# A change to a kernel

A Trainium2 kernel in Tile for eight cores. Each change is traced through the code before it is run; then its result is given, and at the end why.

## The inputs

From the reference program:

~~~python
kernel_name = 'mk_seq_preln_d1_jaxref_r4_c894bc'
~~~

The reference program's inputs, by name, type and shape, before any split over the cores:

~~~text
L0_attn_x: bfloat16 [4, 2048, 256]
L0_attn_wq: bfloat16 [256, 256]
L0_attn_bq: bfloat16 [256]
L0_attn_wk: bfloat16 [256, 256]
L0_attn_bk: bfloat16 [256]
L0_attn_wv: bfloat16 [256, 256]
L0_attn_bv: bfloat16 [256]
L0_attn_wo: bfloat16 [256, 256]
L0_attn_bo: bfloat16 [256]
L0_ffn_Wg: bfloat16 [8, 256, 256]
L0_ffn_Wu: bfloat16 [8, 256, 256]
L0_ffn_Wd: bfloat16 [8, 256, 256]
L0_ffn_Wr: bfloat16 [256, 8]
L0_ffn_temperature: bfloat16 [1]
~~~

## The kernel

This version passes the check below.

~~~python
from concourse import bass, mybir
F32 = mybir.dt.float32
BF16 = mybir.dt.bfloat16
I32 = mybir.dt.int32
ALU = mybir.AluOpType
ACTF = mybir.ActivationFunctionType
ENG = mybir.EngineType
GOLDEN_CENTER = 0.36787944117144233
GOLDEN_LOWER = 0.5 - 0.28768207245178085
GOLDEN_UPPER = 0.5
def input_shard_spec():
    return {"L0_attn_x": (("core_a", "core_b"), None, None)}
MANUAL = {ENG.PE, ENG.DVE, ENG.Activation, ENG.Pool}
class Kern:
    CHUNKS = ((0, 256), (256, 256), (512, 256), (768, 128), (896, 128))
    WARM = 10
    KEEP = 800
    SPILL = 5
    LAG = 2
    def __init__(self, tc, ins, outs):
        self.tc, self.nc = tc, tc.nc
        self.ins, self.out = ins, outs[0]
        self.qa, self.qb, self.due = [], [], []
        self.cols, self.gu = 0, 0
        self.late, self.tiny, self.qd, self.scalers, self.downs = [], [], [], [], 0
    def setup(self):
        nc, tc, ins = self.nc, self.tc, self.ins
        cp = self.const
        x = ins["L0_attn_x"]
        g = nc.gpsimd
        self.pid = nc.partition_id()
        self.par = self.pid % 2
        def load(name, shape, src, eng=None):
            t = cp.tile(shape, BF16, name=name)
            (eng or nc.sync).dma_start(out=t[:], in_=src)
            return t
        w2 = lambda n: ins["L0_attn_" + n][:, :].rearrange("(k p) n -> p k n", p=128)
        row = lambda n: ins["L0_attn_" + n][:].rearrange("(o n) -> o n", o=1)
        xin = lambda c: x[0, 512 * c:512 * (c + 1), :].rearrange("(j p) d -> p j d", p=128)
        xs0 = cp.tile([128, 4, 256], BF16, name="x0")
        for h, e in ((0, nc.sync), (1, nc.scalar)):
            e.dma_start(out=xs0[:, 2 * h:2 * h + 2, :], in_=xin(0)[:, 2 * h:2 * h + 2, :])
        self.x_sb = [xs0]
        self.wraw, self.brow = {}, {}
        self.wraw["wk"] = load("wk", [128, 2, 256], w2("wk"), nc.scalar)
        self.wraw["wq"] = load("wq", [128, 2, 256], w2("wq"), nc.sync)
        self.brow["bk"] = load("bk", [1, 256], row("bk"))
        self.brow["bq"] = load("bq", [1, 256], row("bq"))
        self.wraw["wv"] = load("wv", [128, 2, 256], w2("wv"), nc.sync)
        self.bvb = load("bvb", [128, 256], ins["L0_attn_bv"][:].partition_broadcast(128))
        for c in (1, 2, 3):
            self.x_sb.append(load(f"x{c}", [128, 4, 256], xin(c)))
        self.bob = load("bob", [128, 256], ins["L0_attn_bo"][:].partition_broadcast(128))
        self.tb = load("tb", [128, 1], ins["L0_ffn_temperature"][:].partition_broadcast(128))
        self.xo = cp.tile([128, 8, 256], BF16, name="xo")
        for i in range(8):
            nc.sync.dma_start(out=self.xo[:, i, :], in_=x[0, bass.ds(self.par + 256 * i, 128, step=2), :])
        self.wo = load("wo", [128, 2, 256], w2("wo"))
        self.wr = load("wr", [128, 2, 8], ins["L0_ffn_Wr"][:, :].rearrange("(k p) n -> p k n", p=128))
        self.wg = cp.tile([128, 8, 2, 256], BF16, name="wg")
        self.wu = cp.tile([128, 8, 2, 256], BF16, name="wu")
        self.wd = cp.tile([128, 8, 2, 256], BF16, name="wd")
        for e2 in range(4):
            for t, n in ((self.wg, "Wg"), (self.wu, "Wu"), (self.wd, "Wd")):
                nc.sync.dma_start(out=t[:, 2 * e2:2 * e2 + 2, :, :],
                                  in_=ins["L0_ffn_" + n][2 * e2:2 * e2 + 2, :, :].rearrange("e (k p) n -> p e k n", p=128))
        self.ident = cp.tile([128, 128], BF16, name="ident")
        g.memset(self.ident[:], 1.0)
        g.affine_select(out=self.ident[:], in_=self.ident[:], compare_op=ALU.is_equal, fill=0.0,
                        base=0, pattern=[[-1, 128]], channel_multiplier=1)
        self.mhalf = cp.tile([128, 4], F32, name="mhalf")
        g.memset(self.mhalf[:], -0.5)
        one = cp.tile([1, 1], BF16, name="one")
        nc.vector.memset(one[:], 1.0)
        z = self.zero = cp.tile([128, 512], BF16, name="zero")
        nc.vector.memset(z[:].bitcast(I32), 0)
        w = self.psd.tile([128, 2, 256], F32, name="pd")
        for _ in range(self.WARM):
            self.mm(w[:].rearrange("p a b -> p (a b)"), self.ident[:], z[:], True, True)
        act = cp.tile([1, 1], F32, name="act")
        nc.scalar.activation(out=act[:], in_=one[:], func=ACTF.Exp)
        self.wpad, self.bias = {}, {}
        brow = {}
        for n in ("wk", "wq"):
            w = cp.tile([128, 2, 16, 32], BF16, name=n + "p")
            (nc.vector if n == "wk" else g).memset(w[:].bitcast(I32), 0)
            self.wpad[n] = w
        for n in ("bk", "bq"):
            b = cp.tile([1, 16, 32], BF16, name=n + "p")
            g.memset(b[:].bitcast(I32), 0)
            brow[n] = b
        for n in ("wk", "wq"):
            nc.scalar.copy(self.wpad[n][:, :, :, 0:16], self.wraw[n][:].rearrange("p k (h i) -> p k h i", i=16))
        pt = self.ps.tile([128, 512], F32, name="pbias", tag="gu")
        for m, n in enumerate(("bk", "bq")):
            nc.scalar.copy(brow[n][:, :, 0:16], self.brow[n][:].rearrange("p (h i) -> p h i", i=16))
            bf = brow[n][:].rearrange("p h i -> p (h i)")
            for q in range(4):
                nc.tensor.matmul(pt[:, 4 * m + q:4 * m + q + 1], bf[:, 128 * q:128 * (q + 1)], one[:], start=True, stop=True)
            for k in range(2):
                nc.tensor.matmul(pt[:, 8 + 2 * m + k:9 + 2 * m + k], self.brow[n][:, 128 * k:128 * (k + 1)], one[:], start=True, stop=True)
        bs = cp.tile([128, 12], F32, name="bs")
        nc.scalar.copy(bs[:], pt[:, 0:12])
        self.bias = {"bk": bs[:, 0:4], "bq": bs[:, 4:8], "uk": bs[:, 8:10], "uq": bs[:, 10:12]}
    def init_v(self, c):
        self.nc.gpsimd.memset(self.V[c][:].bitcast(I32)[:, :, :, 8:16], 0x3F803F80)
    def init_kq(self, c):
        for q in range(4):
            self.nc.gpsimd.memset(self.QT[q][c][:].bitcast(I32), 0)
            self.nc.gpsimd.memset(self.KT[q][c][:].bitcast(I32), 0)
    def setup_mask(self):
        nc, cp = self.nc, self.const
        g = nc.gpsimd
        it = cp.tile([128, 64], I32, name="it")
        g.iota(it[:], pattern=[[2, 64]], base=0, channel_multiplier=-1)
        two = cp.tile([128, 2], F32, name="two")
        g.memset(two[:, 0:1], 0.0)
        g.memset(two[:, 1:2], 1.0)
        parf = cp.tile([128, 1], F32, name="parf")
        g.tensor_copy(parf[:], two[:, bass.ds(nc.gpsimd.partition_id() % 2, 1)])
        itf = cp.tile([128, 64], F32, name="itf")
        g.tensor_copy(itf[:], it[:])
        self.mask = cp.tile([128, 1, 1, 64], BF16, name="mask")
        g.tensor_scalar(out=self.mask[:, 0, 0, :], in0=itf[:], scalar1=parf[:, 0:1], scalar2=0.0, op0=ALU.add, op1=ALU.is_ge)
    def bias_xo(self, i):
        self.nc.gpsimd.tensor_add(self.xo[:, i, :], self.xo[:, i, :], self.bob[:])
    def setup3(self):
        nc, cp = self.nc, self.const
        tf = cp.tile([128, 1], F32, name="tf")
        tb = self.tb
        nc.vector.tensor_copy(tf[:], tb[:])
        self.tinv = cp.tile([128, 1], F32, name="tinv")
        nc.vector.reciprocal(self.tinv[:], tf[:])
        nc.vector.tensor_scalar(out=self.tinv[:], in0=self.tinv[:], scalar1=0.5, scalar2=None, op0=ALU.mult)
    def ln_stats(self, src, n, name):
        nc, wp = self.nc, self.small
        st = wp.tile([128, n, 6], F32, name=name + "st")
        mv = wp.tile([128, n, 2], F32, name=name + "mv")
        for j in range(n):
            nc.vector.bn_stats(out=st[:, j, :], in_=src(j))
        for j in range(n):
            nc.vector.bn_aggr(out=mv[:, j, :], in_=st[:, j, :])
        v = wp.tile([128, n], F32, name=name + "v")
        nc.gpsimd.tensor_scalar(out=v[:], in0=mv[:, :, 1], scalar1=1.0, scalar2=1e-5, op0=ALU.mult, op1=ALU.add)
        r = wp.tile([128, n], F32, name=name + "r")
        nc.gpsimd.tensor_tensor(out=r[:], in0=v[:], in1=self.mhalf[:, 0:n], op=ALU.pow)
        return mv, r
    def mm(self, out, lhsT, rhs, start, stop, **kw):
        m = lhsT.shape[-1]
        for r in range(0, m, 32):
            self.nc.tensor.matmul(out[r:r + 32], lhsT[:, r:r + 32], rhs, start=start, stop=stop, **kw)
        self.cols += rhs.free_size()
    def tr(self, out, in_):
        for r in range(0, in_.shape[-1], 32):
            self.nc.tensor.transpose(out[r:r + 32], in_[:, r:r + 32], self.ident[:])
        self.cols += 128
    def ln_apply(self, src, dst, mv, r, n):
        for j in range(n):
            self.nc.vector.tensor_scalar(out=dst[:, j, :], in0=src(j), scalar1=mv[:, j, 0:1], scalar2=r[:, j:j + 1],
                                         op0=ALU.subtract, op1=ALU.mult)
    def proj0(self):
        nc = self.nc
        x = self.x_sb[0]
        xn = self.work.tile([128, 4, 256], BF16, name="xn")
        st = [self.ln_stats(lambda j: x[:, 2 * h + j, :], 2, "l1") for h in range(2)]
        pts = [self.ps.tile([128, 2, 256], BF16, name="ptr", tag="gu") for h in range(2)]
        for h in range(2):
            mv, r = st[h]
            self.ln_apply(lambda j: x[:, 2 * h + j, :], xn[:, 2 * h:2 * h + 2], mv, r, 2)
            for t in range(2):
                for k in range(2):
                    self.tr(pts[h][:, k, 128 * t:128 * (t + 1)], xn[:, 2 * h + t, 128 * k:128 * (k + 1)])
        nc.scalar.copy(self.xnT[0][:, :, 0:256], pts[0][:])
        nc.vector.tensor_copy(self.xnT[0][:, :, 256:512], pts[1][:])
        wk = self.wpad["wk"][:].rearrange("p k h i -> p k (h i)")
        wq = self.wpad["wq"][:].rearrange("p k h i -> p k (h i)")
        def kq_k(g, eng):
            pk = self.ps.tile([128, 512], F32, name="pk", tag="gu")
            for k in range(2):
                self.mm(pk, wk[:, k, 128 * g:128 * (g + 1)], self.xnT[0][:, k, :], k == 0, k == 1)
            if eng is nc.scalar:
                nc.scalar.activation(out=self.KT[g][0][:], in_=pk[:], func=ACTF.Identity, bias=self.bias["bk"][:, g:g + 1], scale=1.0)
            else:
                nc.vector.tensor_scalar(out=self.KT[g][0][:], in0=pk[:], scalar1=self.bias["bk"][:, g:g + 1], scalar2=None, op0=ALU.add)
        def kq_q(g):
            pq = self.ps.tile([128, 256], F32, name="pq", tag="gu")
            for k in range(2):
                nc.tensor.matmul(pq[:], wq[:, k, 128 * g:128 * (g + 1)], self.xnT[0][:, k, bass.ds(self.par, 256, step=2)], start=(k == 0), stop=(k == 1))
            nc.vector.tensor_scalar(out=self.QT[g][0][:], in0=pq[:], scalar1=self.bias["bq"][:, g:g + 1], scalar2=None, op0=ALU.add)
        kq_k(0, nc.scalar)
        kq_q(0)
        V = self.v_pieces(0)
        return [lambda: kq_k(1, nc.vector), lambda: kq_q(1), V[0], V[1],
                lambda: kq_k(2, nc.vector), lambda: kq_q(2), lambda: kq_k(3, nc.vector), lambda: kq_q(3)]
    def v_pieces(self, c):
        nc = self.nc
        def p_v(h):
            def f():
                pv = self.ps.tile([128, 2, 256], F32, name="pv", tag="gu")
                for jj in range(2):
                    j = 2 * h + jj
                    for k in range(2):
                        self.mm(pv[:, jj, :], self.xnT[c][:, k, 128 * j:128 * (j + 1)], self.wraw["wv"][:, k, :], k == 0, k == 1)
                nc.vector.tensor_tensor(out=self.V[c][:, 2 * h:2 * h + 2, :, 0:16], in0=pv[:].rearrange("p j (h i) -> p j h i", i=16),
                                        in1=self.bvb[:].rearrange("p (o h i) -> p o h i", o=1, i=16).to_broadcast([128, 2, 16, 16]), op=ALU.add)
            return f
        return [p_v(0), p_v(1)]
    def ln_pieces(self, c):
        x = self.x_sb[c]
        st = {}
        def p_st():
            st["mv"], st["r"] = self.ln_stats(lambda j: x[:, j, :], 4, "l1")
        def p_ln():
            self.xn[c] = self.work.tile([128, 4, 256], BF16, name="xn")
            self.ln_apply(lambda j: x[:, j, :], self.xn[c], st["mv"], st["r"], 4)
        return p_st, p_ln
    def proj_pieces(self, c):
        nc = self.nc
        def p_tr():
            xn = self.xn[c]
            pt = self.ps.tile([128, 2, 512], BF16, name="ptr", tag="gu")
            for j in range(4):
                for k in range(2):
                    self.tr(pt[:, k, 128 * j:128 * (j + 1)], xn[:, j, 128 * k:128 * (k + 1)])
            nc.vector.tensor_copy(self.xnT[c][:], pt[:])
        def spread(dst, src, h):
            for g in range(2):
                for r in range(4):
                    nc.sync.dma_start(out=dst[2 * h + g][c][32 * r:32 * r + 16, :], in_=src[64 * g + 16 * r:64 * g + 16 * r + 16, :])
        def p_k(h):
            def f():
                pk = self.ps.tile([128, 512], F32, name="pk", tag="gu")
                for k in range(2):
                    self.mm(pk, self.wraw["wk"][:, k, 128 * h:128 * (h + 1)], self.xnT[c][:, k, :], k == 0, k == 1)
                ku = self.work.tile([128, 512], BF16, name="ku")
                nc.vector.tensor_scalar(out=ku[:], in0=pk[:], scalar1=self.bias["uk"][:, h:h + 1], scalar2=None, op0=ALU.add)
                spread(self.KT, ku, h)
            return f
        def p_q(h):
            def f():
                pq = self.ps.tile([128, 256], F32, name="pq", tag="gu")
                for k in range(2):
                    nc.tensor.matmul(pq[:], self.wraw["wq"][:, k, 128 * h:128 * (h + 1)], self.xnT[c][:, k, bass.ds(self.par, 256, step=2)], start=(k == 0), stop=(k == 1))
                qu = self.work.tile([128, 256], BF16, name="qu")
                nc.vector.tensor_scalar(out=qu[:], in0=pq[:], scalar1=self.bias["uq"][:, h:h + 1], scalar2=None, op0=ALU.add)
                spread(self.QT, qu, h)
            return f
        return [p_tr, p_k(0), p_q(0), p_k(1), p_q(1)] + self.v_pieces(c)
    def pairs(self, q0, n):
        d = q0 // 64
        full = lambda js, col: [(j, 0, n, col + n * i) for i, j in enumerate(js)]
        if n == 256:
            res = [([(d + 3, 192, 64, 0), (d, 0, 256, 64)], 320, ((0, 2),)),
                   ([(d + 1, 64, 64, 0), (d + 2, 128, 128, 64), (d + 1, 128, 128, 192)], 320, ((0, 2),))]
            res[0] = (res[0][0][::-1],) + res[0][1:]
            rest = [(j, j + 1) for j in range(0, d, 2)]
        else:
            x = 2 if d % 4 == 2 else 1
            js = list(range(d))
            tail, js = js[d - x:], js[:d - x]
            res = [([(d, 0, 128, 64), (d + 1, 64, 64, 0)] + full(tail, 192), 192 + n * x, ((0, 2),))]
            rest, m = [], -(-len(js) // 4)
            for i in range(m):
                k = -(-len(js) // (m - i))
                rest.append(js[:k])
                js = js[k:]
        return res + [(full(js, 0), n * len(js), ()) for js in rest]
    def later(self, n, f):
        self.due.append([n, f])
    def run_due(self):
        for d in self.due:
            d[0] -= 1
        now = [f for n, f in self.due if n <= 0]
        self.due = [d for d in self.due if d[0] > 0]
        for f in now:
            f()
    def attn(self):
        nc = self.nc
        seq = []
        for c, (q0, nq) in enumerate(self.CHUNKS):
            for g in range(4):
                ps = self.pairs(q0, nq)
                done = 0
                tot = sum(len(p[0]) for p in ps)
                for n, (blks, w, masks) in enumerate(ps):
                    seq.append(dict(c=c, g=g, blks=blks, w=w, masks=masks, first=done, tot=tot, last=(n == len(ps) - 1), start=(n == 0), P={}))
                    done += len(blks)
        N = len(seq)
        left = {c: sum(1 for s in seq if s["c"] == c) for c in range(len(self.CHUNKS))}
        O = None
        self.Osb = {}
        credit = 0.0
        c0 = -1
        self.qk(seq[0], 0)()
        for n in range(N + self.LAG):
            if n < N:
                self.qk(seq[n], 1)()
            self.pop_tiny(2)
            ex = self.qk(seq[n + 1], 0) if n + 1 < N else None
            self.cols = self.gu = 0
            if n < N:
                c = seq[n]["c"]
                rem = left[c]
                if c != c0:
                    c0 = c
                    self.start_chunk(c)
                todo = len(self.qa) + self.downs
                credit = min(2.0, credit + todo / (rem + (self.SPILL if n + rem < N else 0))) if todo else 0.0
                if self.qa:
                    if credit >= 1 and self.qa[0][0]:
                        self.qa.pop(0)[1]()
                        credit -= 1
            if ex:
                ex()
            if n >= self.LAG:
                a = seq[n - self.LAG]
                if a["start"]:
                    O = self.pso.tile([128, 512], F32, name="O")
                self.av(a, O)
                if a["last"]:
                    nq = self.CHUNKS[a["c"]][1]
                    ob = self.osb.tile([128, 256], BF16, name="Osb")
                    nc.vector.tensor_copy(ob[:, 0:nq], O[:, 0:nq])
                    self.Osb[a["g"]] = ob
                    if a["g"] == 3:
                        self.post(a["c"], dict(self.Osb))
            self.pop_tiny(2)
            if n < N:
                self.run_due()
                for _ in range(-(-len(self.qb) // rem)):
                    self.qb.pop(0)()
                    self.pop_tiny(1)
                while credit >= 1:
                    if self.qa and not self.qa[0][0]:
                        self.qa.pop(0)[1]()
                    elif self.qd:
                        self.qd.pop(0)()
                        self.downs -= 1
                    else:
                        break
                    credit -= 1
                self.run_scale()
                left[c] -= 1
                if n >= self.LAG and not a["last"]:
                    while self.cols < self.KEEP * seq[n]["w"] / 512:
                        self.mm(O[:, 256:512], self.ident[:], self.zero[:, 0:256], False, False, skip_group_check=True)
            self.flush_late()
        self.tail, self.fin = True, None
        while not self.fin or self.downs:
            self.run_due()
            if self.qa:
                self.qa.pop(0)[1]()
            if self.qd:
                self.qd.pop(0)()
                self.downs -= 1
            self.run_scale()
            self.flush_late()
            if not self.fin:
                self.pop_tiny(99)
        self.fin()
        while self.due:
            self.run_due()
    def run_scale(self):
        if self.scalers and self.scalers[0]():
            self.scalers.pop(0)
    def pop_tiny(self, k):
        for _ in range(k):
            if self.tiny:
                self.tiny.pop(0)()
    def flush_late(self):
        while self.late:
            self.late.pop(0)()
            self.pop_tiny(1)
    def start_chunk(self, c):
        if c < 3:
            self.qb += self.proj_pieces(c + 1)
        if c < 2:
            a, b = self.ln_pieces(c + 2)
            self.later(3, a)
            self.later(5, b)
    def qk(self, s, u):
        nc = self.nc
        g, w = s["g"], s["w"]
        q0, nq = self.CHUNKS[s["c"]]
        qt, qs = q0 // 256, q0 % 256
        S = self.pss.tile([128, 2, 512], F32, name="S")
        P = self.pp.tile([128, 2, 512], BF16, name="P")
        for (j, qo, k, col) in s["blks"]:
            for b in range(2):
                r = 2 * u + b
                nc.tensor.matmul(S[:, b, col:col + k], self.KT[g][j // 4][32 * r:32 * r + 32, 128 * (j % 4):128 * (j % 4 + 1)],
                                 self.QT[g][qt][32 * r:32 * r + 32, qs + qo:qs + qo + k], start=True, stop=True)
        s["P"][u] = P
        def ex():
            nc.scalar.activation(out=P[:, :, 0:w], in_=S[:, :, 0:w], func=ACTF.Exp, scale=0.25)
            for col, m in s["masks"]:
                v = P[:, :, col:col + 64 * m].rearrange("p b (m t) -> p b m t", t=64)
                nc.gpsimd.tensor_mul(v, v, self.mask[:].to_broadcast([128, 2, m, 64]))
        return ex
    def av(self, s, O):
        nc = self.nc
        g = s["g"]
        nq = self.CHUNKS[s["c"]][1]
        for i, (j, qo, k, col) in enumerate(s["blks"]):
            for r in range(4):
                nc.tensor.matmul(O[32 * r:32 * r + 32, qo:qo + k], self.V[j // 4][:, j % 4, 4 * g + r, :], s["P"][r // 2][:, r % 2, col:col + k],
                                 start=(s["first"] + i == 0), stop=(s["first"] + i == s["tot"] - 1))
    def post(self, c, Osb):
        nc = self.nc
        q0, nq = self.CHUNKS[c]
        T = nq // 128
        st = {}
        def p1():
            for t in range(T):
                self.bias_xo(q0 // 128 + t)
            pt = self.ps.tile([128, 2, 16, 32], BF16, name="pot", tag="gu")
            for t in range(T):
                for g in range(4):
                    self.tr(pt[:, t, 4 * g:4 * g + 4, :].rearrange("p h i -> p (h i)"), Osb[g][:, 128 * t:128 * (t + 1)])
            rc = self.small.tile([128, 2, 16, 1], F32, name="rc")
            nc.vector.reciprocal(rc[:, 0:T], pt[:, 0:T, :, 16:17])
            on = self.work.tile([128, 2, 16, 16], BF16, name="on")
            for t in range(T):
                nc.vector.tensor_tensor(out=on[:, t], in0=pt[:, t, :, 0:16], in1=rc[:, t].to_broadcast([128, 16, 16]), op=ALU.mult)
            st["on"] = on
            self.later(1, p2)
        def p2():
            pt = self.ps.tile([128, 2, 256], BF16, name="pat", tag="gu")
            on = st["on"][:].rearrange("p t h i -> p t (h i)")
            for k in range(2):
                for t in range(T):
                    self.tr(pt[:, k, 128 * t:128 * (t + 1)], on[:, t, 128 * k:128 * (k + 1)])
            at = self.work.tile([128, 2, 256], BF16, name="at")
            nc.vector.tensor_copy(at[:, :, 0:nq], pt[:, :, 0:nq])
            st["at"] = at
            self.later(1, p3)
        def p3():
            px = self.ps.tile([128, 2, 256], F32, name="px", tag="gu")
            at = st["at"]
            for t in range(T):
                for k in range(2):
                    self.mm(px[:, t, :], at[:, k, 128 * t:128 * (t + 1)], self.wo[:, k, :], k == 0, k == 1)
            x1 = self.x1p.tile([128, 2, 256], F32, name="x1")
            i0 = q0 // 128
            nc.vector.tensor_tensor(out=x1[:, 0:T], in0=px[:, 0:T], in1=self.xo[:, i0:i0 + T, :], op=ALU.add)
            st["x1"] = x1
            st["mv"], st["r"] = self.ln_stats(lambda t: x1[:, t, :], T, "l2")
            self.later(1, p3b)
        def p3b():
            x1 = st["x1"]
            xn = self.work.tile([128, 2, 256], BF16, name="xn2")
            self.ln_apply(lambda t: x1[:, t, :], xn, st["mv"], st["r"], T)
            st["xn"] = xn
            self.later(1, p4)
        def p4():
            pt = self.ps.tile([128, 2, 256], BF16, name="pxt", tag="gu")
            for k in range(2):
                for t in range(T):
                    self.tr(pt[:, k, 128 * t:128 * (t + 1)], st["xn"][:, t, 128 * k:128 * (k + 1)])
            xt = self.x1p.tile([128, 2, 256], BF16, name="xt2")
            nc.vector.tensor_copy(xt[:, :, 0:nq], pt[:, :, 0:nq])
            st["xt"] = xt
            self.later(1, p5)
        def p5():
            pl = self.ps.tile([128, 2, 8], F32, name="pl", tag="gu")
            for t in range(T):
                for k in range(2):
                    self.mm(pl[:, t, :], st["xt"][:, k, 128 * t:128 * (t + 1)], self.wr[:, k, :], k == 0, k == 1)
            if c == len(self.CHUNKS) - 1:
                self.route(pl, T, st, None)
                self.fin = lambda: self.last_ffn(c, st)
            else:
                self.route(pl, T, st, lambda: self.later(1, p6))
                self.ffn_pieces(c, st)
        def p6():
            pw = self.ps.tile([16, 128], BF16, name="pw", tag="gu")
            nc.tensor.transpose(pw[0:8 * T], st["W"][:, :, 0:T].rearrange("p e t -> p (e t)"), self.ident[:])
            wt = self.work.tile([16, 128], BF16, name="wt")
            nc.vector.tensor_copy(wt[0:8 * T], pw[0:8 * T])
            dr = self.dram.tile([16, 128], BF16, name=f"wdr{c}")
            nc.sync.dma_start(out=dr[0:8 * T], in_=wt[0:8 * T])
            wb = self.wbp.tile([128, 8, 256], BF16, name="wb")
            nc.sync.dma_start(out=wb[:, :, 0:nq], in_=dr[0:8 * T].rearrange("a q -> (a q)").partition_broadcast(128).rearrange("p (e q) -> p e q", e=8))
            st["wb"] = wb
            self.later(2, lambda: st.update(ready=True))
        self.later(1, p1)
    def route(self, pl, N, st, done):
        nc, sp = self.nc, self.small
        v = nc.vector
        T = lambda n, k=8: sp.tile([128, N, k], F32, name=f"{n}{N}")
        th, z, d, ds, w, fb, m8, rp, fw, u = (T(n) for n in ("th", "zone", "d", "dist", "rw", "fb", "m8", "rep", "fw", "u"))
        ws, no, rs = (T(n, 1) for n in ("ws", "no", "rs"))
        last = done is None
        W = st["W"] = sp.tile([128, 8, N], F32 if last else BF16, name=f"W{N}{last}")
        nc.scalar.activation(out=th[:], in_=pl[:, 0:N, :], func=ACTF.Tanh, scale=self.tinv[:, 0:1])
        q = self.tiny.append
        def exps():
            nc.scalar.activation(out=w[:], in_=ds[:], func=ACTF.Exp, scale=-10.0)
            nc.scalar.activation(out=fb[:], in_=ds[:], func=ACTF.Exp, scale=-1.0 / 0.3)
        def start():
            q(lambda: v.tensor_scalar(out=d[:], in0=th[:], scalar1=0.5, scalar2=0.5 - GOLDEN_CENTER, op0=ALU.mult, op1=ALU.add))
            q(lambda: v.scalar_tensor_tensor(out=ds[:], in0=d[:], scalar=-1.0, in1=d[:], op0=ALU.mult, op1=ALU.max))
            q(lambda: v.tensor_scalar(out=z[:], in0=th[:], scalar1=2 * GOLDEN_LOWER - 1, scalar2=None, op0=ALU.is_ge))
            q(lambda: v.scalar_tensor_tensor(out=z[:], in0=th[:], scalar=2 * GOLDEN_UPPER - 1, in1=z[:], op0=ALU.is_le, op1=ALU.mult))
            if self.tail:
                q(exps)
                rest()
            else:
                q(lambda: self.later(1, lambda: (exps(), self.later(1, rest))))
        def rest():
            q(lambda: v.tensor_mul(w[:], w[:], z[:]))
            for t in range(N):
                q(lambda t=t: v.max(out=m8[:, t, :], in_=fb[:, t, :]))
            q(lambda: v.tensor_reduce(out=ws[:], in_=w[:], axis=mybir.AxisListType.X, op=ALU.add))
            q(lambda: v.memset(m8[:, :, 2:8], 2.0))
            q(lambda: v.tensor_scalar(out=no[:], in0=ws[:], scalar1=1e-8, scalar2=None, op0=ALU.is_lt))
            for t in range(N):
                q(lambda t=t: v.match_replace(out=rp[:, t, :], in_to_replace=m8[:, t, :], in_values=fb[:, t, :], imm_value=0.0))
            q(lambda: v.tensor_sub(fw[:], fb[:], rp[:]))
            for t in range(N):
                q(lambda t=t: v.scalar_tensor_tensor(out=u[:, t, :], in0=fw[:, t, :], scalar=no[:, t, :], in1=w[:, t, :], op0=ALU.mult, op1=ALU.add))
            q(lambda: v.tensor_reduce(out=rs[:], in_=u[:], axis=mybir.AxisListType.X, op=ALU.add))
            q(lambda: v.tensor_scalar(out=rs[:], in0=rs[:], scalar1=1e-8, scalar2=None, op0=ALU.max))
            q(lambda: v.reciprocal(rs[:], rs[:]))
            for t in range(N):
                q(lambda t=t: v.tensor_scalar(out=W[:, :, t], in0=u[:, t, :], scalar1=rs[:, t, :], scalar2=0.5, op0=ALU.mult, op1=ALU.mult))
            if done:
                q(done)
        if self.tail:
            start()
        else:
            self.later(1, start)
    def ffn_pieces(self, c, st):
        nc = self.nc
        q0, nq = self.CHUNKS[c]
        T = nq // 128
        ne = 256 // nq
        U = 8 // ne
        H, A, HW = {}, {}, {}
        D = {}
        def mm(ps, w, u):
            for e in range(ne):
                for i in range(2):
                    for k in range(2):
                        self.mm(ps[:, e, i, :], w[:, ne * u + e, k, 128 * i:128 * (i + 1)], st["xt"][:, k, 0:nq], k == 0, k == 1)
        shape = [128, ne, 2, nq]
        def ps(name):
            if self.tail:
                t = self.pss.tile([128, 2, 512], F32, name="S")
                return t[:, 0, :].rearrange("p (e i q) -> p e i q", e=ne, i=2)
            return self.ps.tile(shape, F32, name=name, tag="gu")[:]
        def gate(u):
            def f():
                pg = ps("pg")
                mm(pg, self.wg, u)
                t = self.work.tile(shape, BF16, name="tanh", tag="tanh")
                nc.scalar.activation(out=t[:], in_=pg, func=ACTF.Tanh, scale=0.5)
                def fin():
                    a = self.work.tile(shape, BF16, name="sil", tag="sil")
                    nc.vector.scalar_tensor_tensor(out=a[:], in0=t[:], scalar=1.0, in1=pg, op0=ALU.add, op1=ALU.mult)
                    A[u] = a
                self.late.append(fin)
            return f
        def up(u):
            def f():
                pu = ps("pu")
                mm(pu, self.wu, u)
                def fin():
                    h = self.hp.tile(shape, BF16, name="h", tag="h")
                    nc.vector.tensor_tensor(out=h[:], in0=pu, in1=A.pop(u)[:], op=ALU.mult)
                    H[u] = h
                self.late.append(fin)
            return f
        def scale(u):
            hw = self.hp.tile(shape, BF16, name="hw", tag="hw")
            w = st["wb"][:, ne * u:ne * (u + 1), 0:nq].rearrange("p e (o q) -> p e o q", o=1).to_broadcast(shape)
            nc.gpsimd.tensor_tensor(out=hw[:], in0=H[u][:], in1=w, op=ALU.mult)
            HW[u] = hw
        def down(u):
            def f():
                if u == 0:
                    D["d"] = self.psd.tile([128, 2, 256], F32, name="pd")
                d = D["d"]
                n = 0
                for e in range(ne):
                    for t in range(T):
                        for i in range(2):
                            self.mm(d[:, t, :], HW[u][:, e, i, 128 * t:128 * (t + 1)], self.wd[:, ne * u + e, i, :],
                                    u == 0 and n == 0, u == U - 1 and e == ne - 1 and i == 1, skip_group_check=True)
                            n += 1
                if u == U - 1:
                    y = self.work.tile([128, 2, 256], BF16, name="y")
                    nc.vector.tensor_tensor(out=y[:, 0:T], in0=d[:, 0:T], in1=st["x1"][:, 0:T], op=ALU.add)
                    self.later(1, lambda: self.send(c, y))
            return f
        def next_scale():
            u = D.setdefault("u", 0)
            if u < U and st.get("ready") and u in H:
                scale(u)
                D["u"] += 1
                self.qd.append(down(u))
            return D["u"] == U
        for u in range(U):
            self.qa.append((True, gate(u)))
            self.qa.append((False, up(u)))
        self.scalers.append(next_scale)
        self.downs += U
    def last_ffn(self, c, st):
        nc = self.nc
        q0, nq = self.CHUNKS[c]
        assert nq == 128
        shape = [128, 2, 2, 128]
        d = [self.pss.tile([128, 2, 512], F32, name="S") for _ in range(2)]
        H = {}
        def gu(u):
            p = []
            for w in (self.wg, self.wu):
                t = [self.ps, self.ps, self.psd, self.pso][2 * (u % 2) + len(p)].tile(shape, F32, name="pg", tag=("gu", "gu", "pd", "O")[2 * (u % 2) + len(p)])
                for e in range(2):
                    for i in range(2):
                        for k in range(2):
                            self.mm(t[:, e, i, :], w[:, 2 * u + e, k, 128 * i:128 * (i + 1)], st["xt"][:, k, 0:128], k == 0, k == 1)
                p.append(t)
            t = self.work.tile(shape, BF16, name="tanh", tag="tanh")
            nc.scalar.activation(out=t[:], in_=p[0][:], func=ACTF.Tanh, scale=0.5)
            self.pop_tiny(3)
            a = self.work.tile(shape, BF16, name="sil", tag="sil")
            nc.vector.scalar_tensor_tensor(out=a[:], in0=t[:], scalar=1.0, in1=p[0][:], op0=ALU.add, op1=ALU.mult)
            self.pop_tiny(3)
            h = H[u] = self.hp.tile(shape, BF16, name="h", tag="h")
            nc.vector.tensor_tensor(out=h[:], in0=p[1][:], in1=a[:], op=ALU.mult)
        def dn(u):
            for e in range(2):
                for i in range(2):
                    self.mm(d[u // 2][:, u % 2, 256 * e:256 * (e + 1)], H[u][:, e, i, :], self.wd[:, 2 * u + e, i, :], i == 0, i == 1)
        self.pop_tiny(5)
        for u in range(6):
            if u < 4:
                gu(u)
            if u >= 2:
                dn(u - 2)
        self.pop_tiny(99)
        acc = st["x1"][:, 0, :]
        y = self.work.tile([128, 2, 256], BF16, name="y")
        wf = st["W"]
        for e in range(8):
            src = d[e // 4][:, (e // 2) % 2, 256 * (e % 2):256 * (e % 2) + 256]
            out = y[:, 0, :] if e == 7 else acc
            nc.vector.scalar_tensor_tensor(out=out, in0=src, scalar=wf[:, e, 0:1], in1=acc, op0=ALU.mult, op1=ALU.add)
        self.send(c, y)
    def send(self, c, y):
        nc, tc = self.nc, self.tc
        q0, nq = self.CHUNKS[c]
        T = nq // 128
        rv = self.rvp.tile([128, 8, 256 * T], BF16, name=f"rv{T}")
        with tc.collective(replica_groups=[list(range(8))], shared_outs=[rv[:]], sems=1) as cc:
            (sem,) = cc.sems
            inc = cc.remote_dma_broadcast_einops(rv[:], y[:, 0:T].rearrange("p t d -> p (t d)"), remote_sem=sem, repeat="R p f -> S p R f")
            cc.wait_inc(sem, inc, acquire=[rv[:]])
        o = self.out[:, 2 * q0:2 * (q0 + nq), :].rearrange("b (t p two) d -> b p t two d", two=2, p=128)
        r = rv[:].rearrange("p (b two) (t d) -> b p t two d", two=2, d=256)
        for b in range(4):
            for t in range(T):
                eng = nc.scalar if self.tail and b % 2 else nc.sync
                eng.dma_start(out=o[b, :, t], in_=r[b, :, t])
    def run(self):
        tc = self.tc
        with (
            tc.sbuf_pool(name="const", bufs=1) as self.const,
            tc.sbuf_pool(name="work", bufs=2) as self.work,
            tc.sbuf_pool(name="small", bufs=2) as self.small,
            tc.sbuf_pool(name="x1p", bufs=3) as self.x1p,
            tc.sbuf_pool(name="wbp", bufs=2) as self.wbp,
            tc.sbuf_pool(name="rvp", bufs=2) as self.rvp,
            tc.sbuf_pool(name="hp", bufs=9) as self.hp,
            tc.sbuf_pool(name="osb", bufs=8) as self.osb,
            tc.sbuf_pool(name="pp", bufs=8) as self.pp,
            tc.tile_pool(name="dram", bufs=1, space=bass.MemoryType.DRAM) as self.dram,
            tc.psum_pool(name="ps", bufs=2) as self.ps,
            tc.psum_pool(name="psd", bufs=1) as self.psd,
            tc.psum_pool(name="pso", bufs=1) as self.pso,
            tc.psum_pool(name="pss", bufs=2) as self.pss,
        ):
            with tc.manual_schedule(engines=MANUAL):
                cp = self.const
                self.xnT = [cp.tile([128, 2, 512], BF16, name=f"xnT{c}") for c in range(4)]
                self.KT = [[cp.tile([128, 512], BF16, name=f"KT{g}_{c}") for c in range(4)] for g in range(4)]
                self.QT = [[cp.tile([128, 256], BF16, name=f"QT{g}_{c}") for c in range(4)] for g in range(4)]
                self.V = [cp.tile([128, 4, 16, 32], BF16, name=f"V{c}") for c in range(4)]
                self.tail = False
                self.setup()
                p0 = self.proj0()
                self.xn = {}
                self.init_v(0)
                self.setup_mask()
                st, ln = self.ln_pieces(1)
                st()
                self.later(2, ln)
                for c in (1, 2, 3):
                    self.init_v(c)
                    self.init_kq(c)
                self.setup3()
                self.qb += p0
                self.attn()
def kernel(tc, ins, outs):
    Kern(tc, ins, outs).run()
~~~

## The check

Each version is built for the chip and then run in the instruction-level simulator with its race detector on. The run must end, and the outputs must be finite and agree with the reference within bounds. A version can fail by a data race, a semaphore race, a deadlock, NaN or inf, wrong values, a read of memory that it has not written, or a refusal by the build. The simulator fills memory that was never written with NaN and refuses most reads of bytes that still belong to an earlier tile. Tile gives a tile its slot at its first write; tiles of one tag take their slots in the order in which the code first writes them, while other ready work may be reordered; a deadlock over slots is found when the kernel is built.

## Change 1, to the kernel above

~~~diff
--- before.py
+++ after.py
@@ -225,8 +225,7 @@
             nc.vector.tensor_copy(self.xnT[c][:], pt[:])
         def spread(dst, src, h):
             for g in range(2):
-                for r in range(4):
-                    nc.sync.dma_start(out=dst[2 * h + g][c][32 * r:32 * r + 16, :], in_=src[64 * g + 16 * r:64 * g + 16 * r + 16, :])
+                nc.sync.dma_start(out=dst[2 * h + g][c][:].rearrange("(r i) n -> r i n", i=32)[:, 0:16, :], in_=src[64 * g:64 * g + 64, :].rearrange("(r i) n -> r i n", i=16))
         def p_k(h):
             def f():
                 pk = self.ps.tile([128, 512], F32, name="pk", tag="gu")
~~~

### Trace

1. The diff has one hunk, inside `spread` in `proj_pieces`. The loop over `r` goes, and four DMAs per `g` become one. Destination: `dst[2*h+g][c][:].rearrange("(r i) n -> r i n", i=32)[:, 0:16, :]`. Source: `src[64*g:64*g+64, :].rearrange("(r i) n -> r i n", i=16)`. Touched are `KT`/`QT` tiles of `const` and `ku`/`qu` of `work`. No PSUM bank, tag or explicit semaphore changes.

2. Do the shapes agree? For K, `dst` is [128, 512], viewed as [4, 32, 512] and cut to [4, 16, 512]. The source, 64 rows, becomes [4, 16, 512]. For Q both are [4, 16, 256]. Dtypes are BF16 on both sides, so no cast occurs and the sync queue is permitted. Counts agree.

3. Does the intended mapping match the old one? At `g`=1, `r`=3 the old code wrote rows 96..111 from source rows 112..127. The new view at r=3, i=0..15 names destination rows 96+i and source rows 64+48+i, the same. At `g`=0, `r`=0 it names rows 0..15 from 0..15. Read as flat row indexing, the change is an identity.

4. How does the machine take that pattern? The destination's dims, counted in rows, are [32, 4], [1, 16], then elements [1, 512]. Dim 0 steps 32 partitions; dim 1 steps one whole partition and is not the leading dim. The Trainium skill's page on DMA states that an SBUF-side pattern whose non-leading dim steps whole partitions builds and runs but mis-addresses: the partition comes from dim 0 alone and later steps are applied inside that partition's row.

5. Does an exemption apply? The same page exempts a destination walked through a DGE shape register. This is a plain `dma_start` with static slices, and no printed line requests such a register. The destination cannot merge its first two dims, since 16 rows do not fill the step of 32. In the source, step 16 with count 16 is contiguous over 64 rows. The printed lines do not show whether any merge is made.

6. Follow the first trip, `c`=1, `h`=0, `g`=0, into `KT[0][1]`. A row holds 512 BF16, or 1024 bytes. Under the rule of step 4, partitions 0, 32, 64 and 96 each receive 16 runs of 1024 bytes, reaching 15×1024 bytes past the tile's start. Only i=0 falls in `KT[0][1]`; the other 15 runs land in whatever `const` bytes follow. For Q, rows are 512 bytes, and 15 runs again fall outside.

7. What is then read? `init_kq(1)` zeroed all of `KT[0][1]`. `qk` contracts rows 32r..32r+31, expecting 16 head rows and 16 zero rows. Rows 1..15 of each head would stay zero, so scores for keys of block 1 would use one component in sixteen. Neighbouring `const` tiles are also overwritten at four partitions. The softmax weights would be finite but wrong.

8. Could the overrun surface otherwise? Tile orders accesses by the tile named, so writes into neighbours may be unordered with their readers, which would be a race. The source, if unmerged, reads past `ku` in its partition and could meet other tiles or unwritten bytes. Those depend on placement, which is not printed.

9. Do order and completion hold within the named tile? The memset in `init_kq` precedes the DMA, and `qk` reads after it; Tile derives both dependencies from the tile. Fewer DMAs remove no hand-written wait. The halves `g`=0 and `g`=1 go to different tiles. No deadlock appears, since `ku` still gets its readers and rotates over two slots. The slowest dim is 4, so at most four DMA engines carry the copy, which costs only time.

10. Could the build stop it? The page says the compiler rejects only the plain transposed form, and this is a block split rather than a transpose. A stricter check by the builder remains possible but is not shown.

11. Weighing: the mapping is right only if rows are flat. The stated hardware rule puts fifteen of sixteen rows in the wrong bytes on every schedule. Wrong attention values are the direct consequence; a race, an out-of-bounds report or a refusal are alternative first signs. The forecast is finite wrong values, with some weight on flat treatment that would let the version pass.

Verdict before the run: it gives wrong values (chance of passing: 30 in 100).

### Result

The version read memory that it had not written, or went out of bounds.

~~~text
concourse.bass_interp.WorkerFailure: Worker process crashed during simulation: 1 (exit code 1), 2 (exit code 1), 3 (exit code 1), 4 (exit code 1), 5 (exit code 1), 6 (exit code 1), 7 (exit code 1), 8 (exit code 1)
Worker 1 raised ValueError: ku_726: access pattern [[8192, 4], [1, 8192]] at element offset 0, with 2-byte elements, spans bytes [0, 16384) of each partition, counted from the tensor's first byte there, but the tensor's bytes there are [0, 1024). On trn2 a run past the end does not wrap into the next partition: it lands on whatever is allocated after the tensor in the same one. Keep the access inside the tensor, or allocate one tensor that covers the whole range
(The other workers' errors are in this exception's `raised`, and on stderr.)
~~~

## Trying a fix

Steps 4 and 8 found it: in ku_726's [[8192, 4], [1, 8192]], 8192 is 16 rows of 512, so 16384 bytes meet a 1024-byte row. The destination of step 6 has the same slip. Interleaving zero rows needs only one partition step, 2, and still one DMA per group.

~~~diff
--- before.py
+++ after.py
@@ -91,8 +91,8 @@
             brow[n] = b
         for n in ("wk", "wq"):
-            nc.scalar.copy(self.wpad[n][:, :, :, 0:16], self.wraw[n][:].rearrange("p k (h i) -> p k h i", i=16))
+            nc.scalar.copy(self.wpad[n][:].rearrange("p k h (i two) -> p k h i two", two=2)[:, :, :, :, 0], self.wraw[n][:].rearrange("p k (h i) -> p k h i", i=16))
         pt = self.ps.tile([128, 512], F32, name="pbias", tag="gu")
         for m, n in enumerate(("bk", "bq")):
-            nc.scalar.copy(brow[n][:, :, 0:16], self.brow[n][:].rearrange("p (h i) -> p h i", i=16))
+            nc.scalar.copy(brow[n][:].rearrange("p h (i two) -> p h i two", two=2)[:, :, :, 0], self.brow[n][:].rearrange("p (h i) -> p h i", i=16))
             bf = brow[n][:].rearrange("p h i -> p (h i)")
             for q in range(4):
@@ -226,5 +226,5 @@
         def spread(dst, src, h):
             for g in range(2):
-                nc.sync.dma_start(out=dst[2 * h + g][c][:].rearrange("(r i) n -> r i n", i=32)[:, 0:16, :], in_=src[64 * g:64 * g + 64, :].rearrange("(r i) n -> r i n", i=16))
+                nc.sync.dma_start(out=dst[2 * h + g][c][:].rearrange("(q two) n -> q two n", two=2)[:, 0, :], in_=src[64 * g:64 * g + 64, :])
         def p_k(h):
             def f():
~~~

Source row 16r+i now goes to partition 32r+2i, so each side has one partition dim and stays inside its row. Chunk 0's padded weights and biases use the same even places, hence QT and KT of all chunks match, and each head's contraction still has 16 values and 16 zeros. The unpadded uk and uq stay right. The remaining risk is a refusal of the stepped views or an imprecise dependency on alternate partitions; both seem small. Chance of passing: 86 in 100.

The patched version passed the check.

The run confirms the alternate-row layout in simulation; the patched version was not run on a chip. The patch cures the fault: each group still has one DMA, and both sides now stay inside their rows. It gives up no part of the change, but ties chunk 0's padded weights and biases to the same even places. The three changed lines were run together, so none is proven alone. No other printed place needs mending.

## Why change 1 failed

The deciding rule is in the Trainium skill's page on DMA and in the message: the partition comes from dim 0 alone, and a later run stays in its partition. The original passing kernel kept to it with one DMA per `r`, from 16 consecutive rows to 16 consecutive rows. The page gives such mis-addressing as measured on trn2, so a chip would be harmed too.

The trace in hindsight. Step 4 found the right rule, but step 8 stopped short: "Those depend on placement, which is not printed." That holds for which bytes the overrun meets, but its extent does not depend on placement: it leaves the row on every schedule, and the message refuses the access for its extent alone. Step 11 then ranked finite wrong values above this certain overrun, assuming that the simulator would let it run through to outputs.

Step 5 looked at merging r with i (`step 16 with count 16 is contiguous over 64 rows`) and left open whether it happens. The message shows that i and n merged and r stayed separate, which the flat steps 8192, 512, 1 allow. Step 6 followed only the destination, while the access reported is the source. Its "reaching 15×1024 bytes past the tile's start" is also off by one run: the sixteenth run starts there, and the runs end 16×1024 bytes past the start, which is 15×1024 past the row's end.

Step 8's possible race with neighbouring tiles was never reached.

To carry over. When several SBUF DMAs over separate partition blocks are merged into one, write out the access pattern and compare the later dims' extent with one partition's row, on source and destination alike. In the simulator an extent beyond the row is an out-of-bounds access before it is a wrong value.
